# Ordering of the projection phase's final `q_out` store against the triangle phase, on the SP and Vector queues

A Trainium2 kernel in raw Bass, reviewed for correctness before it was run.

## The reference

~~~python
import numpy as np
import jax
import jax.numpy as jnp
def _softmax(x, axis=-1):
    return jax.nn.softmax(x, axis=axis)
def _gelu(x):
    return jax.nn.gelu(x, approximate=True)
def _silu(x):
    return jax.nn.silu(x)
def _sigmoid(x):
    return jax.nn.sigmoid(x)
def _layernorm(x, axis=-1, eps=1e-05):
    m = jnp.mean(x, axis=axis, keepdims=True)
    v = jnp.var(x, axis=axis, keepdims=True)
    return (x - m) / jnp.sqrt(v + eps)
def _scatter_add(tgt, idx, src, axis=0):
    return tgt.at[idx].add(src)
def _segment_sum(src, seg, n):
    return jax.ops.segment_sum(src, seg, n)
kernel_name = 'mk_metaformer_d1_conv_nhwc256_r2_0e5ce5'
def setup_inputs(seed: int=0):
    np.random.seed(seed)
    _w = jnp.asarray
    def _rec_inputs():
        import jax
        import jax.numpy as jnp
        _gk = jax.random.key(seed)
        x = -9.26e-05 + 0.9999 * jax.random.normal(jax.random.fold_in(_gk, 1), (1, 192, 192, 128), jnp.float32)
        return x
    x = _rec_inputs()
    def _L0_conv_setup():
        import jax, jax.numpy as jnp
        import numpy as np
        EC = 128
        C = 64
        B, N = (1, 192)
        def _ln(x, g, b, eps=1e-05):
            m = x.mean(-1, keepdims=True)
            v = x.var(-1, keepdims=True)
            return (x - m) / jnp.sqrt(v + eps) * g + b
        key = jax.random.key(seed)
        ks = jax.random.split(key, 16)
        s = 0.02
        d = {'z': jax.random.normal(ks[0], (B, N, N, EC), jnp.float32), 'l_pair': jax.random.normal(ks[1], (B, N, N, EC), jnp.float32), 'protein_pair': jax.random.normal(ks[2], (B, N, N, EC), jnp.float32), 'inter_pair': jax.random.normal(ks[3], (B, N, N, EC), jnp.float32), 'z_mask': jnp.ones((B, N, N), jnp.float32), 'ln_g': jnp.ones((EC,), jnp.float32), 'ln_b': jnp.zeros((EC,), jnp.float32), 'lnc_g': jnp.ones((C,), jnp.float32), 'lnc_b': jnp.zeros((C,), jnp.float32), 'Wg1': s * jax.random.normal(ks[4], (EC, C), jnp.float32), 'bg1': jnp.zeros((C,), jnp.float32), 'Wg2': s * jax.random.normal(ks[5], (EC, C), jnp.float32), 'bg2': jnp.zeros((C,), jnp.float32), 'Wg3': s * jax.random.normal(ks[6], (EC, C), jnp.float32), 'bg3': jnp.zeros((C,), jnp.float32), 'W1': s * jax.random.normal(ks[7], (EC, C), jnp.float32), 'b1': jnp.zeros((C,), jnp.float32), 'W2': s * jax.random.normal(ks[8], (EC, C), jnp.float32), 'b2': jnp.zeros((C,), jnp.float32), 'W3': s * jax.random.normal(ks[9], (EC, C), jnp.float32), 'b3': jnp.zeros((C,), jnp.float32), 'Wend': s * jax.random.normal(ks[10], (EC, EC), jnp.float32), 'bend': jnp.zeros((EC,), jnp.float32), 'Wsum': s * jax.random.normal(ks[11], (C, EC), jnp.float32), 'bsum': jnp.zeros((EC,), jnp.float32)}
        return d
    _L0_conv_all = _L0_conv_setup()
    _L0_conv_in = {k: v for k, v in _L0_conv_all.items() if k in ('l_pair', 'protein_pair', 'inter_pair', 'z_mask', 'ln_g', 'ln_b', 'lnc_g', 'lnc_b', 'Wg1', 'bg1', 'Wg2', 'bg2', 'Wg3', 'bg3', 'W1', 'b1', 'W2', 'b2', 'W3', 'b3', 'Wend', 'bend', 'Wsum', 'bsum')}
    del _L0_conv_all
    def _L0_ffn_setup():
        import math
        import jax, jax.numpy as jnp
        import numpy as np
        CAPACITY_FACTOR = 1.25
        TOP_K = 2
        LN_EPS = 1e-05
        def _layer_norm(x, gamma, beta):
            mu = jnp.mean(x, axis=-1, keepdims=True)
            var = jnp.var(x, axis=-1, keepdims=True)
            return (x - mu) * jax.lax.rsqrt(var + LN_EPS) * gamma + beta
        key = jax.random.key(seed)
        ks = jax.random.split(key, 4)
        B, S, D, F, E = (8, 2048, 128, 256, 8)
        x = jax.random.normal(ks[0], (B, S, D), dtype=jnp.float32)
        Wr = jax.random.normal(ks[1], (D, E), dtype=jnp.float32) / np.sqrt(D)
        br = jnp.zeros((E,), jnp.float32)
        W1 = jax.random.normal(ks[2], (E, D, F), dtype=jnp.float32) / np.sqrt(D)
        b1 = jnp.zeros((E, F), jnp.float32)
        W2 = jax.random.normal(ks[3], (E, F, D), dtype=jnp.float32) / np.sqrt(F)
        b2 = jnp.zeros((E, D), jnp.float32)
        gamma = jnp.ones((D,), jnp.float32)
        beta = jnp.zeros((D,), jnp.float32)
        return {'x': x, 'Wr': Wr, 'br': br, 'W1': W1, 'b1': b1, 'W2': W2, 'b2': b2, 'gamma': gamma, 'beta': beta}
    _L0_ffn_all = _L0_ffn_setup()
    _L0_ffn_in = {k: v for k, v in _L0_ffn_all.items() if k in ('Wr', 'br', 'W1', 'b1', 'W2', 'b2', 'gamma', 'beta')}
    del _L0_ffn_all
    return {'x': x, 'L0_conv_l_pair': _L0_conv_in['l_pair'], 'L0_conv_protein_pair': _L0_conv_in['protein_pair'], 'L0_conv_inter_pair': _L0_conv_in['inter_pair'], 'L0_conv_z_mask': _L0_conv_in['z_mask'], 'L0_conv_ln_g': _L0_conv_in['ln_g'], 'L0_conv_ln_b': _L0_conv_in['ln_b'], 'L0_conv_lnc_g': _L0_conv_in['lnc_g'], 'L0_conv_lnc_b': _L0_conv_in['lnc_b'], 'L0_conv_Wg1': _L0_conv_in['Wg1'], 'L0_conv_bg1': _L0_conv_in['bg1'], 'L0_conv_Wg2': _L0_conv_in['Wg2'], 'L0_conv_bg2': _L0_conv_in['bg2'], 'L0_conv_Wg3': _L0_conv_in['Wg3'], 'L0_conv_bg3': _L0_conv_in['bg3'], 'L0_conv_W1': _L0_conv_in['W1'], 'L0_conv_b1': _L0_conv_in['b1'], 'L0_conv_W2': _L0_conv_in['W2'], 'L0_conv_b2': _L0_conv_in['b2'], 'L0_conv_W3': _L0_conv_in['W3'], 'L0_conv_b3': _L0_conv_in['b3'], 'L0_conv_Wend': _L0_conv_in['Wend'], 'L0_conv_bend': _L0_conv_in['bend'], 'L0_conv_Wsum': _L0_conv_in['Wsum'], 'L0_conv_bsum': _L0_conv_in['bsum'], 'L0_ffn_Wr': _L0_ffn_in['Wr'], 'L0_ffn_br': _L0_ffn_in['br'], 'L0_ffn_W1': _L0_ffn_in['W1'], 'L0_ffn_b1': _L0_ffn_in['b1'], 'L0_ffn_W2': _L0_ffn_in['W2'], 'L0_ffn_b2': _L0_ffn_in['b2'], 'L0_ffn_gamma': _L0_ffn_in['gamma'], 'L0_ffn_beta': _L0_ffn_in['beta']}
def reference(x, L0_conv_l_pair, L0_conv_protein_pair, L0_conv_inter_pair, L0_conv_z_mask, L0_conv_ln_g, L0_conv_ln_b, L0_conv_lnc_g, L0_conv_lnc_b, L0_conv_Wg1, L0_conv_bg1, L0_conv_Wg2, L0_conv_bg2, L0_conv_Wg3, L0_conv_bg3, L0_conv_W1, L0_conv_b1, L0_conv_W2, L0_conv_b2, L0_conv_W3, L0_conv_b3, L0_conv_Wend, L0_conv_bend, L0_conv_Wsum, L0_conv_bsum, L0_ffn_Wr, L0_ffn_br, L0_ffn_W1, L0_ffn_b1, L0_ffn_W2, L0_ffn_b2, L0_ffn_gamma, L0_ffn_beta):
    import jax
    import jax.numpy as jnp
    def _L0_conv_ref(z, l_pair, protein_pair, inter_pair, z_mask, ln_g, ln_b, lnc_g, lnc_b, Wg1, bg1, Wg2, bg2, Wg3, bg3, W1, b1, W2, b2, W3, b3, Wend, bend, Wsum, bsum):
        import jax, jax.numpy as jnp
        import numpy as np
        EC = 128
        C = 64
        B, N = (1, 192)
        def _ln(x, g, b, eps=1e-05):
            m = x.mean(-1, keepdims=True)
            v = x.var(-1, keepdims=True)
            return (x - m) / jnp.sqrt(v + eps) * g + b
        zn = _ln(z, ln_g, ln_b)
        zm = z_mask[..., None]
        pp = _ln(protein_pair, ln_g, ln_b)
        lp = _ln(l_pair, ln_g, ln_b)
        ip = _ln(inter_pair, ln_g, ln_b)
        gate_proj = lambda x, Wg, bg, W, b: jax.nn.sigmoid(x @ Wg + bg) * (x @ W + b)
        ab1 = gate_proj(zn, Wg1, bg1, W1, b1) * zm
        ab2 = gate_proj(zn, Wg2, bg2, W2, b2) * zm
        ab3 = gate_proj(zn, Wg3, bg3, W3, b3) * zm
        pp = gate_proj(pp, Wg2, bg2, W2, b2)
        lp = gate_proj(lp, Wg1, bg1, W1, b1)
        ip = gate_proj(ip, Wg1, bg1, W1, b1)
        g = jax.nn.sigmoid(zn @ Wend + bend)
        block = jnp.einsum('bikc,bkjc->bijc', pp, ab1) + jnp.einsum('bikc,bjkc->bijc', ab2, lp) + ab3 * ip
        out = g * (_ln(block, lnc_g, lnc_b) @ Wsum + bsum) * zm
        return out
    def _L0_ffn_ref(x, Wr, br, W1, b1, W2, b2, gamma, beta):
        import math
        import jax, jax.numpy as jnp
        import numpy as np
        CAPACITY_FACTOR = 1.25
        TOP_K = 2
        LN_EPS = 1e-05
        def _layer_norm(x, gamma, beta):
            mu = jnp.mean(x, axis=-1, keepdims=True)
            var = jnp.var(x, axis=-1, keepdims=True)
            return (x - mu) * jax.lax.rsqrt(var + LN_EPS) * gamma + beta
        B, S, D = x.shape
        E = Wr.shape[1]
        N = B * S
        K = TOP_K
        logits = jnp.mean(x, axis=1) @ Wr + br
        routing_weights = jax.nn.softmax(logits, axis=-1)
        capacity = float(math.ceil(N * CAPACITY_FACTOR / E))
        expected_loads = routing_weights.sum(axis=0) * (N / B)
        scale = jnp.where(expected_loads > capacity, capacity / expected_loads, 1.0)
        routing_weights = jax.nn.softmax(routing_weights * scale, axis=-1)
        rw_tok = jnp.broadcast_to(routing_weights[:, None, :], (B, S, E)).reshape(N, E)
        top_w, top_i = jax.lax.top_k(rw_tok, K)
        top_w = jax.nn.softmax(top_w, axis=-1)
        xf = x.reshape(N, D)
        h = jax.nn.gelu(jnp.einsum('nd,edf->enf', xf, W1) + b1[:, None, :], approximate=False)
        y = jnp.einsum('enf,efd->end', h, W2) + b2[:, None, :]
        w_dense = jnp.zeros((N, E), x.dtype).at[jnp.arange(N)[:, None], top_i].add(top_w)
        out = jnp.einsum('ne,end->nd', w_dense, y).reshape(B, S, D)
        out = _layer_norm(out + x, gamma, beta)
        return out
    def _gn(v, G=32, eps=1e-05):
        B_, H_, W_, C_ = v.shape
        g = v.reshape(B_, H_, W_, G, C_ // G)
        m = jnp.mean(g, axis=(1, 2, 4), keepdims=True)
        s = jnp.var(g, axis=(1, 2, 4), keepdims=True)
        return ((g - m) / jnp.sqrt(s + eps)).reshape(v.shape)
    def _ln_c(v, eps=1e-06):
        m = jnp.mean(v, axis=-1, keepdims=True)
        s = jnp.var(v, axis=-1, keepdims=True)
        return (v - m) / jnp.sqrt(s + eps)
    def _ln_t(v, eps=1e-05):
        m = jnp.mean(v, axis=-1, keepdims=True)
        s = jnp.var(v, axis=-1, keepdims=True)
        return (v - m) / jnp.sqrt(s + eps)
    def _to_tokens(v):
        B_, H_, W_, C_ = v.shape
        return v.reshape(B_, H_ * W_, C_)
    def _from_tokens(t, like):
        return t.reshape(like.shape)
    x = x + _L0_conv_ref(_ln_c(x), L0_conv_l_pair, L0_conv_protein_pair, L0_conv_inter_pair, L0_conv_z_mask, L0_conv_ln_g, L0_conv_ln_b, L0_conv_lnc_g, L0_conv_lnc_b, L0_conv_Wg1, L0_conv_bg1, L0_conv_Wg2, L0_conv_bg2, L0_conv_Wg3, L0_conv_bg3, L0_conv_W1, L0_conv_b1, L0_conv_W2, L0_conv_b2, L0_conv_W3, L0_conv_b3, L0_conv_Wend, L0_conv_bend, L0_conv_Wsum, L0_conv_bsum)
    t = _to_tokens(x)
    t = t + _L0_ffn_ref(_ln_t(t), L0_ffn_Wr, L0_ffn_br, L0_ffn_W1, L0_ffn_b1, L0_ffn_W2, L0_ffn_b2, L0_ffn_gamma, L0_ffn_beta)
    x = _from_tokens(t, x)
    return x
_drawn_inputs = setup_inputs
def setup_inputs(seed=0):
    import zlib
    import numpy as np
    out = dict(_drawn_inputs(seed))
    spreads = {'L0_conv_ln_g': (1.0, 0.6),
     'L0_conv_ln_b': (0.0, 0.363),
     'L0_conv_lnc_g': (1.0, 0.6),
     'L0_conv_lnc_b': (0.0, 0.8),
     'L0_conv_bg1': (0.0, 2.0),
     'L0_conv_bg2': (0.0, 0.8),
     'L0_conv_bg3': (0.0, 2.0),
     'L0_conv_b1': (0.0, 0.1),
     'L0_conv_b2': (0.0, 0.1),
     'L0_conv_b3': (0.0, 2.0),
     'L0_conv_bend': (0.0, 0.8),
     'L0_conv_bsum': (0.0, 0.1),
     'L0_ffn_br': (0.0, 0.1),
     'L0_ffn_b1': (0.0, 0.369),
     'L0_ffn_b2': (0.0, 0.28),
     'L0_ffn_gamma': (1.0, 0.2),
     'L0_ffn_beta': (0.0, 0.1)}
    factors = {'L0_conv_l_pair': 3.866,
     'L0_conv_protein_pair': 4.023,
     'L0_conv_inter_pair': 8.0,
     'L0_conv_Wg1': 8.0,
     'L0_conv_Wg2': 8.0,
     'L0_conv_Wg3': 34.923,
     'L0_conv_W3': 21.996,
     'L0_conv_Wend': 5.034,
     'L0_ffn_Wr': 8.0}
    for name, (base, spread) in spreads.items():
        noise = np.random.default_rng([zlib.crc32(name.encode()), seed]).standard_normal(out[name].shape)
        drawn = base * np.exp(spread * noise) if base else spread * noise
        out[name] = jnp.asarray(drawn.astype(out[name].dtype))
    for name, factor in factors.items():
        out[name] = (out[name] * factor).astype(out[name].dtype)
    return out
~~~

## The kernel before

This version failed with a data race:

~~~text
RaceCondition: Single-core race (core 0)
WRITE(tri) without proper synchronization with prior op READ(q_out) that updates stored_q to 192, but this WRITE only waited on stored_q >= 176. The prior op is SDMA packets on HWDGE queue of SP (qSPDynamicHW) engines 0,1,2,3,4,5,6,7,8,9,10,11,12,13,14,15 (#336 on engine 0).
Prior Instruction I-245 :  SP DMACopy wait:S[q_made]>=72 out=[dt.float32@scratch_q_set+2162688:[[1536, 128], [1, 1536]]] in=[dt.float32@q_out_set:[[1536, 128], [1, 1536]]] queue=qSPDynamicHW mode=Copy oob_is_err=True cce_op=AluOpType.bypass single_packet=False ant_dge_precooked=True  update:S[stored_q]+=16
Current Instruction I-5104 : DVE TensorCopy wait:S[summed_b]>=1 out=[dt.float32@tri_set:[[18432, 128], [1536, 12], [64, 16]]] in=[dt.float32@psO_b_set:[[2048, 128], [1, 192]]] 
~~~

Parts that the change does not touch are left out, as marked.

~~~python
from contextlib import ExitStack
import concourse.bass as bass
from concourse import mybir
F32 = mybir.dt.float32
F32R = mybir.dt.float32r
I32 = mybir.dt.int32
ALU = mybir.AluOpType
ACT = mybir.ActivationFunctionType
AX = mybir.AxisListType
P = 128
N = 192
CH = 128
HID = 64
BLOCK_A = 16
HALF_A = BLOCK_A // 2
NBLK = N // BLOCK_A
LOW = BLOCK_A
HIGH = HALF_A
TPB = LOW + HIGH
NB_HIGH = N - P
CC = 8
NCG = HID // CC
TOKENS = N * N
EXPERTS = 8
FF = 256
NCHUNK = 2 * FF // P
CAPACITY = -(-TOKENS * 5 // (4 * EXPERTS))
EPS5 = 1e-5
EPS6 = 1e-6
RSQRT_MAGIC = 0x5F3759DF
CHUNKS = ((0, 8), (8, 16), (16, 24))
# ... lines 32 to 35 left out
LOAD_COUNT = 16 * (2 + 2)
# ... lines 37 to 56 left out
LN_STEPS = 17
# ... lines 58 to 87 left out
def setup_parts(nc, d, s, ctx, ps):
    sb = lambda name, shape, dt=F32: ctx.enter_context(nc.sbuf_tensor(name, shape, dt))
    sem = lambda name: ctx.enter_context(nc.semaphore(name))
# ... lines 91 to 174 left out
PASSES = (("x", 3, 2), ("pp", 1, 4), ("lp", 1, 4), ("ip", 1, 4))
GROUPS_A = []
# ... lines 177 to 179 left out
NG_A = len(GROUPS_A)
PASS_END = [max(i for i, g in enumerate(GROUPS_A) if g[0] == s_) + 1 for s_ in range(len(PASSES))]
STATS_A = [[] for _ in range(NG_A)]
COEFS_A = [[] for _ in range(NG_A)]
# ... lines 184 to 186 left out
QG = TPB // 4
AT_X, AT_PP, AT_LP, AT_IP = 0, PASS_END[0], PASS_END[1], PASS_END[2]
# ... lines 189 to 198 left out
OPERANDS = ("pp_low", "ab1_low", "ab1_high", "ab2_low", "lp_low", "mov_high", "sta_high")
# ... lines 200 to 207 left out
N_LOADS = 8
def project_phase(nc, d, s):
    with ExitStack() as ctx:
        sb = lambda name, shape, dt=F32: ctx.enter_context(nc.sbuf_tensor(name, shape, dt))
        sem = lambda name: ctx.enter_context(nc.semaphore(name))
# ... lines 213 to 224 left out
        psT = ctx.enter_context(nc.psum_tensor("psT_a", [P, 2, 512], F32))
        psZ = ctx.enter_context(nc.psum_tensor("psZ_a", [P, 3, 2, 512], F32))
# ... lines 227 to 231 left out
        gated, masked, multiplied = sem("gated"), sem("masked"), sem("multiplied")
        stored = [sem("stored_ab"), sem("stored_pp"), sem("stored_lp"), s["stored_q"]]
        setup = setup_parts(nc, d, s, ctx, psZ[:].rearrange("p a b c -> p (a b) c"))
        setup_sync, setup_scalar, setup_gpsimd, setup_vector, setup_tensor, mask_made = setup
# ... lines 236 to 247 left out
        def loops(eng, body):
            body(0, False)
            with eng.Fori(1, NBLK - 1) as n:
                body(n, False)
            body(NBLK - 1, True)
        @block.sync
        def _(sp):
# ... lines 255 to 263 left out
            def body(n, last):
                for i in range(len(PASSES)):
# ... lines 266 to 277 left out
                    else:
                        if last:
                            load_operands(N - BLOCK_A, N, NBLK)
                        sp.wait_ge(q_made, QG * (n + 1))
                        sp.dma_start(d["s_q"][bass.ds(n, 1)].rearrange("o p c -> (o p) c"),
                                     q_out[:].rearrange("p t c -> p (t c)")).then_inc(stored[3], 16)
            body(0, False)
            with sp.Fori(1, NBLK - 1) as n:
                body(n, False)
            load_operands(0, N - BLOCK_A, NBLK - 1)
            body(NBLK - 1, True)
        def norm(wait, engine_op, sem_out, n, G, which, last):
            if ahead(G, 3, last) is None:
# ... lines 291 to 327 left out
        def _(pool):
            def op(x, r, b):
                return nc.gpsimd.tensor_scalar(x, x, r, b, ALU.mult, ALU.add)
            def wait(sem, value):
                wait_by_event(pool, sem, value, pool_passed)
            def times_ab3(n, g):
                if g == 0:
                    need(pool, stored[3], 16 * n)
                pool.wait_ge(multiplied, NG_A * n + AT_IP + g + 1)
                tiles = slice(4 * g, 4 * g + 4)
                nc.gpsimd.tensor_tensor(q_out[:, tiles, :], ip_prod[:, g % 4, :].rearrange("p (t c) -> p t c", t=4),
                                        ab3[:, tiles, :], ALU.mult).then_inc(q_made, 1)
            def body(n, last):
                for G, (i, g, t0, size) in enumerate(GROUPS_A):
                    norm(wait, op, normed_pool, n, G, pool_tiles, last)
                    if i == 0:
                        pool.wait_ge(gated, NG_A * n + G + 1)
                        gates = sig[:, G % 2, 0:size * 3 * HID].rearrange("p (t c) -> p t c", t=size)
                        zm = s["mask"][:, bass.ds(TPB * n + t0, size)].unsqueeze(2).broadcast_to([P, size, 3 * HID])
                        nc.gpsimd.tensor_tensor(gates, gates, zm, ALU.mult).then_inc(masked, 1)
                    if i == 3 and g >= 2:
                        times_ab3(n, g - 2)
                    if i == 0 and g < 2 and not (isinstance(n, int) and n == 0):
                        times_ab3(n - 1, g + QG - 2)
            setup_gpsimd(pool)
            for G in (-3, -2, -1):
                norm(wait, op, normed_pool, 0, G, pool_tiles, False)
            pool.wait_ge(mask_made, 1)
            loops(pool, body)
            for g in (QG - 2, QG - 1):
                times_ab3(NBLK - 1, g)
        @block.tensor
        def _(pe):
            setup_tensor(pe)
            w = s["w_all"]
            pair1 = w[:, 0:6 * HID].rearrange("p (q k c) -> p q k c", q=2, k=3)
            rhs = [w[:, 0:6 * HID], pair1[:, :, 1, :], pair1[:, :, 0, :], pair1[:, :, 0, :]]
            def turn(n, count, grp):
                i, g, t0, size = grp
                pe.wait_ge(normed_act, NG_A * n + count + 1)
                pe.wait_ge(normed_pool, NG_A * n + count + 1)
                need(pe, copied, NG_A * n + count - 1)
                for j in range(size):
                    ins = nc.tensor.transpose(psT[:, count % 2, j * P:j * P + P], tiles_in[i][:, t0 + j, :], s["ident"][:])
                ins.then_inc(turned, 1)
            def body(n, last):
                for G, (i, g, t0, size) in enumerate(GROUPS_A):
                    nxt = ahead(G, 1, last)
                    if nxt:
                        turn(n, *nxt)
                    pe.wait_ge(copied, NG_A * n + G + 1)
                    need(pe, multiplied, NG_A * n + G - 2)
                    for j in range(size):
                        out = psZ[:, G % 3, j, 0:6 * HID] if i == 0 else psZ[:, G % 3, 0, j * P:j * P + P]
                        ins = nc.tensor.matmul(out, xT[:, G % 2, j * P:j * P + P], rhs[i], start=True, stop=True)
                    ins.then_inc(projected, 1)
            turn(0, 0, GROUPS_A[0])
            pe.wait_ge(mask_made, 1)
            loops(pe, body)
        @block.vector
        def _(dve):
            v = nc.vector
            NP = len(PASSES)
            steps = LN_STEPS + 1
            def stats_of(n, i, tiles):
                if tiles[0] == 0:
                    dve.wait_ge(loaded[i], LOAD_COUNT * (n + 1))
                for t in tiles:
                    ins = v.bn_stats(stats[i][:, t, :], tiles_in[i][:, t, :])
                if tiles[-1] == TPB - 1:
                    ins.then_inc(statted, 1)
            def coef_step(n, i, step):
                before = steps * (NP * n + i)
                mulv, addv = (1.0 + EPS5, EPS5 * EPS6) if i == 0 else (1.0, EPS5)
                if step == 0:
                    dve.wait_ge(statted, NP * n + i + 1)
                    if i == 0:
                        need(dve, turned, NG_A * (n - 1) + PASS_END[0])
                if step < LN_STEPS:
                    ln_step(nc, dve, step, own, before, stats[i], work, CH, mulv, addv, coef[i][:, 0, :], coef[i][:, 1, :])
                elif step == LN_STEPS:
                    dve.wait_ge(own, before + LN_STEPS)
                    v.tensor_scalar(coef[i][:, 1, :], coef[i][:, 1, :], 1.0, None, ALU.add).then_inc(own, 1)
                else:
                    dve.wait_ge(own, before + steps)
                    v.tensor_copy(s["coef_x"][:, :, bass.ds(TPB * n, TPB)] if i == 0 else coef_spare[:],
                                  coef[i][:]).then_inc(coefs_ready, 1)
            def body(n, last):
                for G, (i, g, t0, size) in enumerate(GROUPS_A):
                    coefs, tiles = COEFS_A[G], STATS_A[G]
                    for k in range(max(len(coefs), len(tiles))):
                        if k < len(coefs) and not (last and coefs[k][1]):
                            coef_step(n + coefs[k][1], coefs[k][0], coefs[k][2])
                        if k < len(tiles) and not (last and tiles[k][1]):
                            stats_of(n + tiles[k][1], tiles[k][0], [tiles[k][2]])
                    if i == 0:
                        dve.wait_ge(masked, (TPB // 2) * n + g + 1)
                    else:
                        dve.wait_ge(gated, NG_A * n + G + 1)
                    if g == 0 and i < 3:
                        need(dve, stored[i], 48 * n)
                    if i == 0 and g % 2 == 0:
                        need(dve, q_made, QG * (n - 1) + g // 2 + 1)
                    if i == 3:
                        need(dve, q_made, QG * n + g - 3)
                    if i < 3:
                        out = low_out[i][:, :, t0:t0 + size, :] if t0 < LOW else high_out[i][:, :, t0 - LOW:t0 - LOW + size, :]
                        out = out.rearrange("p g a c -> p a g c")
                    gate = sig[:, G % 2, :]
                    if i == 0:
                        z = psZ[:, G % 3, :, :]
                        gate = gate.rearrange("p (t c) -> p t c", t=size)
                        v.tensor_tensor(out, z[:, :, 0:2 * HID].rearrange("p t (g c) -> p t g c", c=CC),
                                        gate[:, :, 0:2 * HID].rearrange("p t (g c) -> p t g c", c=CC), ALU.mult)
                        v.tensor_tensor(ab3[:, t0:t0 + size, :], z[:, :, 2 * HID:3 * HID], gate[:, :, 2 * HID:3 * HID],
                                        ALU.mult).then_inc(multiplied, 1)
                    else:
                        z = psZ[:, G % 3, 0, :].rearrange("p (t c) -> p t c", t=size)[:, :, 0:HID]
                        gate = gate[:, 0:size * HID].rearrange("p (t c) -> p t c", t=size)
                        if i < 3:
                            v.tensor_tensor(out, z.rearrange("p t (g c) -> p t g c", c=CC),
                                            gate.rearrange("p t (g c) -> p t g c", c=CC), ALU.mult).then_inc(multiplied, 1)
                        else:
                            prod = ip_prod[:, g % 4, :].rearrange("p (t c) -> p t c", t=size)
                            v.tensor_tensor(prod, z, gate, ALU.mult).then_inc(multiplied, 1)
            stats_of(0, 0, list(range(TPB)))
            for k in range(steps + 1):
                coef_step(0, 0, k)
            setup_vector(dve)
            stats_of(0, 1, list(range(TPB)))
            loops(dve, body)
def mix_buffers(s):
    shared = s["shared"][:].rearrange("p k a c -> p (k a c)")
    X, Q = 2 * TPB * CH, TPB * HID
    return (shared[:, 0:X].rearrange("p (r t c) -> p r t c", r=2, t=TPB),
            shared[:, X:X + Q].rearrange("p (t c) -> p t c", t=TPB),
            shared[:, X + Q:X + Q + 8 * CH].rearrange("p (r t c) -> p r t c", r=4, t=2))
def load_q(eng, d, s, n, k):
    lo, hi = CHUNKS[k]
    eng.dma_start(mix_buffers(s)[1][:, lo:hi, :].rearrange("p t c -> p (t c)"),
                  d["s_q"][bass.ds(n, 1), :, lo * HID:hi * HID].rearrange("o p c -> (o p) c")).then_inc(s["loaded_q"][k], 16)
def triangle_phase(nc, d, s):
    with ExitStack() as ctx:
        sb = lambda name, shape, dt=F32: ctx.enter_context(nc.sbuf_tensor(name, shape, dt))
        sem = lambda name: ctx.enter_context(nc.semaphore(name))
        sets = [s["operands"], {name: sb(name + "1", [P, N, CC]) for name in OPERANDS}]
        pp_low, ab1_low, ab1_high, ab2_low, lp_low, mov_high, sta_high = ([b[name] for b in sets] for name in OPERANDS)
        ab1T = sb("ab1T", [P, 2, N])
        psT = ctx.enter_context(nc.psum_tensor("psT_b", [P, 2, 512], F32))
        psO = ctx.enter_context(nc.psum_tensor("psO_b", [P, 4, 512], F32))
        loaded = s["operands_loaded"]
        turned, copied, summed, taken = sem("turned_b"), sem("copied_b"), sem("summed_b"), sem("taken_b")
        block = ctx.enter_context(nc.Block())
        def loops(eng, body):
            body(0, False)
            with eng.Fori(1, NCG // 2 - 1) as m:
                body(m, False)
            body(NCG // 2 - 1, True)
        @block.sync
        def _(sp):
            def body(m, last):
                for par in range(2):
                    g = 2 * m + par
                    need(sp, summed, CC * (g - 2) + CC if not isinstance(m, int) or m > 0 else 0)
                    if isinstance(m, int) and g == 0:
                        continue
                    for dst, src in group_loads(sets[par], d, g, 0, N):
                        sp.dma_start(dst, src).then_inc(loaded[par], 16)
            loops(sp, body)
            sp.wait_ge(summed, CC * (NCG - 1))
            sp.wait_ge(s["stored_q"], 16 * NBLK)
            for k in range(len(CHUNKS)):
                load_q(sp, d, s, 0, k)
            for p in range(2):
                for k, ch in enumerate(CHUNKS):
                    load_tiles(sp, mix_buffers(s)[0][:, p], d["x"], p, s["loaded_x"][p][k], ch)
        @block.tensor
        def _(pe):
            ident = s["ident"]
            def turn(m, par, c):
                C = CC * par + c
                if c == 0:
                    pe.wait_ge(loaded[par], 16 * N_LOADS * (m + 2 - par))
                need(pe, copied, 2 * CC * m + C - 1)
                lo, hi, t = ab1_low[par], ab1_high[par], psT[:, C % 2, :]
                nc.tensor.transpose(t[:, 0:P], lo[:, 0:P, c], ident[:])
                nc.tensor.transpose(t[:, P:N], hi[0:64, 0:P, c], ident[0:64, 0:64])
                nc.tensor.transpose(t[0:64, N:N + P], lo[:, P:N, c], ident[:])
                nc.tensor.transpose(t[0:64, N + P:2 * N], hi[0:64, P:N, c], ident[0:64, 0:64]).then_inc(turned, 1)
            def body(m, last):
                for C in range(2 * CC):
                    par, c = divmod(C, CC)
                    if C + 1 < 2 * CC:
                        turn(m, *divmod(C + 1, CC))
                    elif not last:
                        turn(m + 1, 0, 0)
                    pe.wait_ge(copied, 2 * CC * m + C + 1)
                    need(pe, taken, 2 * CC * m + C - 3)
                    out = psO[:, C % 4, :]
                    steps = ((ab1T[:, C % 2, :], pp_low[par][:, :, c]), (lp_low[par][:, :, c], ab2_low[par][:, :, c]),
                             (sta_high[par][:, :, c], mov_high[par][:, :, c]))
                    for k, (sta, mov) in enumerate(steps):
                        nc.tensor.matmul(out[:, 0:N], sta[:, 0:P], mov, start=(k == 0), stop=(k == 2))
                    for h in range(2):
                        for k, (sta, mov) in enumerate(steps):
                            part = mov.rearrange("p (n u) -> p n u", u=BLOCK_A)[:, :, HALF_A * h:HALF_A * h + HALF_A]
                            ins = nc.tensor.matmul(out[64 * h:64 * h + 64, N:N + N // 2], sta[:, P:N], part,
                                                   start=(k == 0), stop=(k == 2))
                    ins.then_inc(summed, 1)
            turn(0, 0, 0)
            loops(pe, body)
        @block.scalar
        def _(act):
            def body(m, last):
                for C in range(2 * CC):
                    par, c = divmod(C, CC)
                    act.wait_ge(turned, 2 * CC * m + C + 1)
                    need(act, summed, 2 * CC * m + C - 1)
                    nc.scalar.copy(ab1T[:, C % 2, :], psT[:, C % 2, 0:N])
                    nc.scalar.copy(sta_high[par][0:64, :, c], psT[0:64, C % 2, N:2 * N]).then_inc(copied, 1)
            loops(act, body)
        @block.vector
        def _(dve):
            tri = s["tri"][:].rearrange("p (n u) c -> p n u c", u=TPB)
            def body(m, last):
                for C in range(2 * CC):
                    dve.wait_ge(summed, 2 * CC * m + C + 1)
                    src = psO[:, C % 4, :]
                    at = bass.ds(2 * CC * m + C, 1)
                    nc.vector.tensor_copy(tri[:, :, 0:LOW, at].rearrange("p n u o -> p n (u o)"),
                                          src[:, 0:N].rearrange("p (n u) -> p n u", u=LOW))
                    nc.vector.tensor_copy(tri[:, :, LOW:TPB, at].rearrange("p n u o -> p n (u o)"),
                                          src[:, N:N + N // 2].rearrange("p (n u) -> p n u", u=HIGH)).then_inc(taken, 1)
            loops(dve, body)
PAIRS = TPB // 2
CHUNK_OF = [k for k, (lo, hi) in enumerate(CHUNKS) for _ in range(lo, hi)]
CHUNK_DMAS = (1, 1, 2)
def mix_phase(nc, d, s):
    with ExitStack() as ctx:
        sb = lambda name, shape, dt=F32: ctx.enter_context(nc.sbuf_tensor(name, shape, dt))
        sem = lambda name: ctx.enter_context(nc.semaphore(name))
        x_in, q_in, xh = mix_buffers(s)
        x2 = sb("x2_c", [P, 2, TPB, CH])
        coef_x, coef_t = sb("coef_x_now", [P, 2, 2, TPB]), sb("coef_t", [P, 2, 2, TPB])
        coef_2 = sb("coef_2_now", [P, 2, 2, TPB])
        tri_n = sb("tri_n", [P, 4, 2, HID])
        xT, gate, y = sb("xT_c", [P, 2, 3 * P]), sb("end_gate", [P, 2, 2, CH]), sb("y_c", [P, 2, 2, CH])
        stats_t, stats_x = sb("stats_t", [P, 2, TPB, 6]), sb("stats_x2", [P, 2, TPB, 6])
        work = sb("work_c", [P, 6, TPB])
        psT = ctx.enter_context(nc.psum_tensor("psT_c", [P, 2, 512], F32))
        psZ = ctx.enter_context(nc.psum_tensor("psZ_c", [P, 2, 512], F32))
        psW = ctx.enter_context(nc.psum_tensor("psW_c", [P, 2, 512], F32))
        chunk_sems = lambda name: [sem(f"{name}_{k}") for k in range(len(CHUNKS))]
        loaded_q, loaded_x = s["loaded_q"], s["loaded_x"]
        stored = [chunk_sems(f"stored_x2{par}") for par in range(2)]
        coefx_ready, normed_act, normed_pool = sem("coefx_ready"), sem("normed_act_c"), sem("normed_pool_c")
        tri_normed, turned, copied, projected, gated, tri_projected = (
            sem(k) for k in ("tri_normed_dve", "turned_c", "copied_c", "projected_c", "gated_c", "tri_projected"))
        tri_normed_act = sem("tri_normed_act")
        added, statted_t, statted_x, pool_passed = sem("added"), sem("statted_t"), sem("statted_x"), sem("pool_passed_c")
        stepped_t, stepped_x, coefst_ready, coefs2_ready = (
            sem(k) for k in ("stepped_t", "stepped_x2", "coefst_ready", "coefs2_ready"))
        y_made, x2_made, routed = sem("y_made"), sem("x2_made"), sem("routed")
        block = ctx.enter_context(nc.Block())
        ROUTE_FROM = 10
        PEELED = 2
        def loops(eng, slot, tail=0):
            for par in range(2):
                for j in range(PAIRS):
                    slot(0, par, j)
            with eng.Fori(1, NBLK // 2 - PEELED) as m:
                for par in range(2):
                    for j in range(PAIRS):
                        slot(m, par, j)
            for m in range(NBLK // 2 - PEELED, NBLK // 2):
                for par in range(2):
                    for j in range(PAIRS):
                        slot(m, par, j)
            for j in range(tail):
                slot(NBLK // 2, j // PAIRS, j % PAIRS)
        def there(m, par):
            return not isinstance(m, int) or 0 <= 2 * m + par < NBLK
        def after(m, par, j, k):
            if j + k >= PAIRS:
                m, par, j = (m, 1, j - PAIRS) if par == 0 else (m + 1, 0, j - PAIRS)
            return (m, par, j + k) if there(m, par) else None
        def next_block(m, par):
            return (m, 1) if par == 0 else (m + 1, 0)
        def last_block(m, par):
            return (m, 0) if par == 1 else (m - 1, 1)
        def to_add(m, par, j):
            if isinstance(m, int) and (m, par) == (0, 0):
                block = (0, 1) if j < PAIRS // 2 else (1, 0)
                return [block + (2 * j % PAIRS + i,) for i in range(2)]
            return [(m + 1, par, j)] if there(m + 1, par) else []
        @block.sync
        def _(sp):
            for k, (lo, hi) in enumerate(CHUNKS):
                sp.wait_ge(added, hi // 2)
                load_q(sp, d, s, 1, k)
            def slot(m, par, j):
                n = 2 * m + par
                for am, apar, pair in to_add(m, par, j):
                    k = CHUNK_OF[2 * pair]
                    if 2 * pair + 2 == CHUNKS[k][1] and there(*next_block(am, apar)):
                        sp.wait_ge(added, PAIRS * (2 * am + apar) + pair + 1)
                        load_q(sp, d, s, 2 * am + apar + 1, k)
                for k, (lo, hi) in enumerate(CHUNKS):
                    if j == hi // 2 - 1:
                        sp.wait_ge(x2_made, PAIRS * n + hi // 2)
                        sp.dma_start(d["s_x2"][bass.ds(n, 1), :, lo * CH:hi * CH].rearrange("o p c -> (o p) c"),
                                     x2[:, par, lo:hi, :].rearrange("p t c -> p (t c)")).then_inc(stored[par][k], 16)
                        if there(m + 1, par):
                            load_tiles(sp, x_in[:, par], d["x"], n + 2, loaded_x[par][k], (lo, hi))
            loops(sp, slot)
            for par in range(2):
                for k in range(len(CHUNKS)):
                    sp.wait_ge(stored[par][k], 16 * NBLK // 2)
        def norm_x(wait, op, sem_out, m, par, j, which):
            n, t = 2 * m + par, 2 * j + which
            k = CHUNK_OF[t]
            if j == 0:
                wait(coefx_ready, n + 1)
            if 2 * j == CHUNKS[k][0]:
                wait(loaded_x[par][k], 16 * CHUNK_DMAS[k] * (m + 1))
            if not isinstance(m, int) or PAIRS * n + j > 3:
                wait(turned, PAIRS * n + j - 3)
            op(xh[:, j % 4, which, :], x_in[:, par, t, :], coef_x[:, par, 0, t:t + 1], coef_x[:, par, 1, t:t + 1]
               ).then_inc(sem_out, 1)
        def norm_tri(eng, op, sem_out, m, par, j, which):
            n, t = 2 * m + par, 2 * j + which
            if j == 0:
                eng.wait_ge(coefst_ready, n + 1)
            need(eng, turned, PAIRS * n + j - 3)
            op(tri_n[:, j % 4, which, :], s["tri"][:, bass.ds(TPB * n + t, 1), :].rearrange("p o c -> p (o c)"),
               coef_t[:, par, 0, t:t + 1], coef_t[:, par, 1, t:t + 1]).then_inc(sem_out, 1)
        @block.scalar
        def _(act):
            def op(out, x, r, b):
                return nc.scalar.activation(out, x, ACT.Identity, bias=b, scale=r)
            def copy_turned(m, par, j):
                c = PAIRS * (2 * m + par) + j
                act.wait_ge(turned, c + 1)
                need(act, tri_projected, c - 1)
                nc.scalar.copy(xT[:, j % 2, :], psT[:, j % 2, 0:3 * P]).then_inc(copied, 1)
            def slot(m, par, j):
                c = PAIRS * (2 * m + par) + j
                three, one = after(m, par, j, 3), after(m, par, j, 1)
                if three:
                    norm_x(act.wait_ge, op, normed_act, *three, 0)
                    norm_tri(act, op, tri_normed_act, *three, 0)
                if one:
                    copy_turned(*one)
                act.wait_ge(projected, c + 1)
                need(act, y_made, c - 1)
                nc.scalar.activation(gate[:, j % 2], psZ[:, j % 2, 0:2 * CH].rearrange("p (t c) -> p t c", t=2),
                                     ACT.Sigmoid).then_inc(gated, 1)
            for j in range(3):
                norm_x(act.wait_ge, op, normed_act, 0, 0, j, 0)
                norm_tri(act, op, tri_normed_act, 0, 0, j, 0)
            copy_turned(0, 0, 0)
            loops(act, slot)
        @block.gpsimd
        def _(pool):
            def op(out, x, r, b):
                return nc.gpsimd.tensor_scalar(out, x, r, b, ALU.mult, ALU.add)
            def wait(sem, value):
                wait_by_event(pool, sem, value, pool_passed)
            def add_q(m, par, j):
                n, k = 2 * m + par, CHUNK_OF[2 * j]
                if 2 * j == CHUNKS[k][0]:
                    pool.wait_ge(loaded_q[k], 16 * (n + 1))
                pair = s["tri"][:, bass.ds(TPB * n + 2 * j, 2), :]
                nc.gpsimd.tensor_tensor(pair, pair, q_in[:, 2 * j:2 * j + 2, :], ALU.add).then_inc(added, 1)
            def slot(m, par, j):
                n = 2 * m + par
                three = after(m, par, j, 3)
                if three:
                    norm_x(wait, op, normed_pool, *three, 1)
                for pair in to_add(m, par, j):
                    add_q(*pair)
                k = CHUNK_OF[2 * j]
                pool.wait_ge(y_made, PAIRS * n + j + 1)
                if 2 * j == CHUNKS[k][0]:
                    need(pool, stored[par][k], 16 * m)
# ... lines 713 to 862 left out
def route_phase(nc, d, s):
    with ExitStack() as ctx:
        sb = lambda name, shape, dt=F32: ctx.enter_context(nc.sbuf_tensor(name, shape, dt))
        sem = lambda name: ctx.enter_context(nc.semaphore(name))
        E = EXPERTS
# ... lines 868 to 880 left out
        ps = ctx.enter_context(nc.psum_tensor("ps_route", [P, 4, 512], F32))
# ... lines 882 to 943 left out
        def _(dve):
            chain = Chain(dve, own)
            v = nc.vector
            L = chain.link
# ... lines 948 to 1004 left out
GROUPS_D = TPB // 4
def ffn_phase(nc, d, s):
    with ExitStack() as ctx:
        sb = lambda name, shape, dt=F32: ctx.enter_context(nc.sbuf_tensor(name, shape, dt))
        sem = lambda name: ctx.enter_context(nc.semaphore(name))
# ... lines 1010 to 1016 left out
        psT = ctx.enter_context(nc.psum_tensor("psT_d", [P, 2, 512], F32))
        psH = ctx.enter_context(nc.psum_tensor("psH_d", [P, NCHUNK, 512], F32))
        psY = ctx.enter_context(nc.psum_tensor("psY_d", [P, 2, 512], F32))
# ... lines 1020 to 1027 left out
        NG = GROUPS_D
        def loops(eng, slot, tail=0):
            for n in range(2):
                for g in range(NG):
                    slot(n, g, False)
            with eng.Fori(2, NBLK - 1) as n:
                for g in range(NG):
                    slot(n, g, False)
            for g in range(NG):
                slot(NBLK - 1, g, True)
            for g in range(tail):
                slot(NBLK, g, True)
        def back(n, g, k):
            if g >= k:
                return (n, g - k) if not isinstance(n, int) or n < NBLK else None
            return None if isinstance(n, int) and n == 0 else (n - 1, g - k + NG)
        def following(n, g, last, k=1):
            if g + k < NG:
                return (n, g + k) if not isinstance(n, int) or n < NBLK else None
            return None if last else (n + 1, g + k - NG)
        @block.sync
        def _(sp):
# ... lines 1050 to 1070 left out
            loops(sp, slot)
            store(NBLK - 1, 1)
            store(NBLK - 1, 2)
            for k in range(len(CHUNKS)):
                sp.wait_ge(stored[k], 16 * CHUNK_DMAS[k] * NBLK)
        @block.scalar
        def _(act):
# ... lines 1078 to 1088 left out
            def slot(n, g, last):
                if not (isinstance(n, int) and n == NBLK):
                    for f in range(NCHUNK):
                        act.wait_ge(raised, NCHUNK * (NG * n + g) + f + 1)
# ... lines 1093 to 1133 left out
        def _(pool):
            def spread(row):
                return row.unsqueeze(1).broadcast_to([P, 4, CH])
            def slot(n, g, last):
                four = back(n, g, 4)
                if four:
                    m, h = four
                    pool.wait_ge(u_made, NG * m + h + 1)
                    nc.gpsimd.tensor_tensor(u[:, h % 2], u[:, h % 2], spread(s["gamma"][:]), ALU.mult).then_inc(scaled, 1)
                if not (isinstance(n, int) and n == NBLK):
                    k = CHUNK_OF[4 * g]
                    pool.wait_ge(normed, NG * n + g + 1)
# ... lines 1146 to 1154 left out
        def _(dve):
# ... lines 1156 to 1190 left out
            def slot(n, g, last):
                one, two, four = (back(n, g, k) for k in (1, 2, 4))
                nxt, nxt2 = following(n, g, last), following(n, g, last, 2)
                for step in range(LN_STEPS):
# ... lines 1195 to 1202 left out
                    if step == 11 and nxt:
                        split_low(*nxt)
                if not (isinstance(n, int) and n == NBLK):
                    dve.wait_ge(lowered, NG * n + g + 1)
                    dve.wait_ge(xb_made, NG * n + g + 1)
# ... lines 1208 to 1211 left out
def metaformer_kernel(nc, x, l_pair, protein_pair, inter_pair, z_mask, ln_g, ln_b, lnc_g, lnc_b, Wg1, bg1, Wg2, bg2,
# ... lines 1213 to 1218 left out
    scratch = lambda name, shape: nc.dram_tensor(name, shape, F32, kind="Internal").ap()
    d["s_ab"] = scratch("scratch_ab", (N, 2 * NCG, N * CC))
    d["s_pp"] = scratch("scratch_pp", (N, NCG, N * CC))
    d["s_lp"] = scratch("scratch_lp", (N, NCG, N * CC))
    d["s_q"] = scratch("scratch_q", (NBLK, P, TPB * HID))
    d["s_x2"] = scratch("scratch_x2", (NBLK, P, TPB * CH))
    with ExitStack() as ctx:
        s = {}
        for name, shape in (("ident", [P, P]), ("ones", [P, P]), ("w_all", [P, 6 * HID + CH]), ("ws2", [P, 2 * CH]),
                            ("mask", [P, NBLK * TPB]), ("coef_x", [P, 2, NBLK * TPB]), ("coef_2", [P, 2, NBLK * TPB]),
                            ("w1", [P, 2 * FF]), ("w2", [P, NCHUNK, CH]), ("b1", [P, NCHUNK]), ("b2", [P, CH]),
                            ("gamma", [P, CH]), ("beta", [P, CH])):
            s[name] = ctx.enter_context(nc.sbuf_tensor(name, shape, F32))
        for name in ("w1_high", "w1_low"):
            s[name] = ctx.enter_context(nc.sbuf_tensor(name, [P, 2 * FF], F32R))
        s["x2"] = ctx.enter_context(nc.sbuf_tensor("x2_d", [P, TPB, CH], F32))
        s["x2_loaded"] = [ctx.enter_context(nc.semaphore(f"loaded_d_{k}")) for k in range(len(CHUNKS))]
        s["stored_q"], s["normed_d"] = (ctx.enter_context(nc.semaphore(k)) for k in ("stored_q", "normed_d"))
        s["xh_d"] = ctx.enter_context(nc.sbuf_tensor("xh_d", [P, 2, 4, CH], F32))
        chunk_sems = lambda name: [ctx.enter_context(nc.semaphore(f"{name}_{k}")) for k in range(len(CHUNKS))]
        s["loaded_q"], s["loaded_x"] = chunk_sems("loaded_qc"), [chunk_sems(f"loaded_xc{par}") for par in range(2)]
        s["operands_loaded"] = [ctx.enter_context(nc.semaphore(f"loaded_{k}")) for k in ("even", "odd")]
        s["shared"] = ctx.enter_context(nc.sbuf_tensor("shared", [P, len(OPERANDS), N, CC], F32))
        s["operands"] = {name: s["shared"][:, k] for k, name in enumerate(OPERANDS)}
        project_phase(nc, d, s)
        with nc.sbuf_tensor("tri", [P, NBLK * TPB, HID], F32) as tri:
            s["tri"] = tri
            triangle_phase(nc, d, s)
            with nc.psum_tensor("psR", [P, 512], F32) as psR:
# ... lines 1248 to 1251 left out
_CONV = ['l_pair', 'protein_pair', 'inter_pair', 'z_mask', 'ln_g', 'ln_b', 'lnc_g', 'lnc_b', 'Wg1', 'bg1', 'Wg2', 'bg2',
         'Wg3', 'bg3', 'W1', 'b1', 'W2', 'b2', 'W3', 'b3', 'Wend', 'bend', 'Wsum', 'bsum']
_FFN = ['Wr', 'br', 'W1', 'b1', 'W2', 'b2', 'gamma', 'beta']
_INS = ['x'] + ['L0_conv_' + n for n in _CONV] + ['L0_ffn_' + n for n in _FFN]
def kernel(**inputs):
# ... lines 1257 to 1262 left out
    for name in _INS:
        a = _np.ascontiguousarray(inputs[name])
        arrays[f"in_{name}_dram"] = a
        args.append(nc.dram_tensor(f"in_{name}_dram", a.shape, _mybir.dt.from_np(a.dtype), kind="ExternalInput").ap())
    out = nc.dram_tensor("out_0_dram", (1, N, N, CH), F32, kind="ExternalOutput").ap()
# ... lines 1268 to 1271 left out
~~~

## The change

The projection phase ends with an SP DMA that stores `q_out` to scratch, and the SBUF behind `q_out` is then handed to the triangle phase, whose `tri` tensor lands on it. The change makes the two queues that write recycled SBUF early in the triangle phase wait for that store. SP waits for all twelve stores before it issues any load in the triangle phase, and the Vector engine waits for the same count before its first copy into `tri`. SP's later wait on the same count, ahead of the `load_q` prefetch, is dropped because the earlier one covers it.

~~~diff
--- before.py
+++ after.py
@@ -484,8 +484,9 @@
                 body(m, False)
             body(NCG // 2 - 1, True)
         @block.sync
         def _(sp):
+            sp.wait_ge(s["stored_q"], 16 * NBLK)
             def body(m, last):
                 for par in range(2):
                     g = 2 * m + par
                     need(sp, summed, CC * (g - 2) + CC if not isinstance(m, int) or m > 0 else 0)
@@ -494,9 +495,8 @@
                     for dst, src in group_loads(sets[par], d, g, 0, N):
                         sp.dma_start(dst, src).then_inc(loaded[par], 16)
             loops(sp, body)
             sp.wait_ge(summed, CC * (NCG - 1))
-            sp.wait_ge(s["stored_q"], 16 * NBLK)
             for k in range(len(CHUNKS)):
                 load_q(sp, d, s, 0, k)
             for p in range(2):
                 for k, ch in enumerate(CHUNKS):
@@ -548,8 +548,9 @@
             loops(act, body)
         @block.vector
         def _(dve):
             tri = s["tri"][:].rearrange("p (n u) c -> p n u c", u=TPB)
+            dve.wait_ge(s["stored_q"], 16 * NBLK)
             def body(m, last):
                 for C in range(2 * CC):
                     dve.wait_ge(summed, 2 * CC * m + C + 1)
                     src = psO[:, C % 4, :]
~~~

## The check

The check is the build for the chip, then a run in the instruction-level simulator with its race detector on. The run must end, and the outputs must be finite and agree with the reference within bounds. The ways it can end:

A. it passes
B. a data race: two accesses to the same memory (SBUF, PSUM or DRAM) that nothing orders, a PSUM bank conflict among them
C. a semaphore race: a wait that different increments can meet, or an increment or clear that is not ordered with a wait and can change what the wait sees
D. deadlock or hang: instructions wait on each other for ever, whether the build finds the cycle, the simulator stops, or the run times out
E. NaN or inf turns up in an output or on the way
F. wrong values: finite, but they differ from the reference by more than the check allows
G. a read of memory that was never written or still holds another tile's data, or an access out of bounds
H. the build refuses the kernel: no space, an operand or instruction that the hardware rules do not allow, or a check of the builder such as low-precision accumulation
I. the chip stops the program with an error

## The review, before the run

**The reported pair.** `q_out` is read by the SP DMA that ends `.then_inc(stored[3], 16)`, and `stored[3]` is `s["stored_q"]`. Its bytes are later written by the Vector copies into `tri`. The old Vector path knew only 176, which is the value behind Pool's `need(pool, stored[3], 16 * n)` at n = 11. The new `dve.wait_ge(s["stored_q"], 16 * NBLK)` asks for 192. It precedes the loop on the same in-order queue, so every copy into `tri` follows it.

**Counts.** In projection, SP runs `body(0)`, `Fori(1, 11)` for ten trips, then `body(11)`. That is twelve stores of 16, so 192 is exactly reachable and is the final total. Pool cannot begin block n's product before `16 * n`, so two stores of this semaphore are never in flight together. No partial sum can satisfy the wait.

**Deadlock.** SP has already waited `q_made >= 72` before issuing the last store, so completion needs no further engine. Neither new wait sits ahead of anything that store needs. The semaphore belongs to the outer context, so it survives the end of `project_phase`.

**Other writers of recycled SBUF.**
- `tri` takes 288·64·4 = 73,728 bytes per partition. `sets[1]` takes 7·6,144 = 43,008 and `ab1T` takes 1,536.
- SP loads into `sets[1]` now follow SP's own wait for 192.
- ScalarE writes `sta_high[1]` only after `turned`, which follows `loaded[1]`, which follows SP's wait.
- ScalarE's first write of `ab1T` does not inherit the 192. If allocation follows declaration order, `sets[1]` separates `ab1T` from `tri` by 43,008 bytes. The 6,144-byte `q_out`, which overlaps `tri`, cannot reach it.
- PE writes only PSUM here, and Pool is idle in this phase.

**The other projection stores.** `stored_ab`, `stored_pp` and `stored_lp` feed the last `load_operands(N - BLOCK_A, N, NBLK)`, which reads the rows they write. Its body is not shown. The earlier run got past those DRAM reads without a report, so SP must have waited for the stores. Vector inherits this through `loaded[0]`, `turned`, `copied` and `summed`.

**The removed wait.** `load_q` reads `d["s_q"]` from SP, after the new wait in SP program order. The mix phase's later `load_q` calls are also on SP. Overwriting `sets[0]` is still guarded by `summed >= 56`, the end of group 6, its last user. `mix_buffers` needs 6,144 + 1,536 + 1,024 = 8,704 of `shared`'s 10,752 elements.

**Triangle pipeline past the old stopping point.**
- `psT` has two banks: turn C needs `copied >= C - 1`.
- `psO` has four banks: matmul C needs `taken >= C - 3`. `taken` rides on the second of the two Vector copies.
- `ab1T` has two slots: copy C needs `summed >= C - 1`.
- Reloading a set for group g needs `summed >= 8(g - 1)`, the end of group g − 2.
- `loaded[0]` expects 128·(m + 2), because group 0 is loaded in two pieces. `loaded[1]` expects 128·(m + 1).
- The high-half matmuls start after the low half has closed, so clearing written-bits in the shared bank loses no open sum.

**Mix phase, visible part.** `q_in` reloads wait on `added`, `x_in` reloads wait on `x2_made`, and `x2` reuse waits on `stored[par][k]`. The `to_add` lists stay in range in the peeled trips. `xh` and `tri_n` have four slots guarded by `turned`.

**Build and numerics.** No allocation, shape, dtype or arithmetic changes. The predecessor built and ran into the triangle phase.

**Least trust.** The earlier run stopped at Vector's first `tri` write, so everything after it is unexercised by that report. Large parts of mix, route and FFN are not shown. A second race exposed by the same early prefetching is the main remaining risk. The repaired edge itself is closed.

A 82%, B 8%, C 2%, D 2%, E 1%, F 3%, G 1%, H 1%, I 0%.

Forecast: A.

## The result

The version passed the check.

## Why

**The reported pair.** The last SP store reads `q_out` and raises `stored_q` to 192. The Vector copy that waits for `summed_b` at 1 then writes `tri` over the same bytes. In that run Vector was known to be past only 176. That value fits Pool's `need(pool, stored[3], 16 * n)` at n = 11, passed on through `q_made`.

The new `dve.wait_ge(s["stored_q"], 16 * NBLK)` stands before the Vector loop, so every copy into `tri` comes after 192.

**Why Vector needs its own wait.** SP's wait alone does not cover the first copies. In the triangle body SP skips group 0 (`if isinstance(m, int) and g == 0:` then `continue`), because `load_operands` issues that group during the projection phase.

The chain for group 0 is `loaded[0]`, `turned`, `copied`, `summed`, and for its first seven channels none of it passes SP's new wait; PE's eighth sum comes after its wait for `loaded[1]`. By this reading, a version with only SP's wait would keep the reported race; that was not run.

**The count.** SP stores `q_out` once per block: one peeled block, ten loop trips and one peeled block, which is 12 × 16 = 192.
- A wait of `16 * (NBLK - 1)` is 176, which is what Vector already knew, so the race would stay.
- A wait above 192 would never be met.
- Pool waits for `16 * n` before it overwrites `q_out` for block n, and SP waits for `QG * (n + 1)` products before storing, which is 72 at the end. So two stores of this semaphore are never in flight together, and early increments of a later store cannot fill in for an earlier one.

**No cycle.** SP passes `q_made` at 72 and issues the last store before it reaches its new wait. Vector's part in those products also precedes its own wait. At SP's wait only the DMA's completion is outstanding. At Vector's wait SP's store may be outstanding too, and it needs nothing further from Vector.

**The moved SP wait.** It now precedes every triangle load into `sets[1]`. `load_q` still comes later on the same queue, so its read of `d["s_q"]` is still ordered after the stores. The retained `sp.wait_ge(summed, CC * (NCG - 1))` is 56. That is the end of group 6, the last user of `sets[0]`, whose memory `load_q` overwrites. Dropping that line as well would let the prefetch land on operands still being read.

**ScalarE.** Its first `ab1T` write belongs to group 0 and does not wait for 192. It is safe only if `ab1T` does not lie on `q_out`. The report shows that `q_out` overlaps `tri`, and `sets[1]` is declared between `tri` and `ab1T`; no address is printed.

**What the evidence settles.** The earlier run failed on this pair, and the run with both waits passed, so the change as a whole removes the race. No run has only one of the two waits, so the runs do not show what SP's earlier wait adds; it may be precaution. The pass covers the phases after the old stopping point, including those not reprinted, without showing which line orders each access there.

## On a chip

The Trainium skill's page "DMA: Bandwidth & Descriptors" says that only the full count of a DMA's increments means all its data has landed; the wait for 192 meets this, because 192 is the total of all twelve `q_out` stores. How large the numerical differences are on a chip, and what time the earlier SP wait costs, nothing shown settles.

## The review in hindsight

The forecast was right. Two steps decided it: matching 176 to Pool's wait at n = 11 and 192 to twelve stores of 16, and seeing that the Vector wait precedes the whole loop. The check that SP issues the last store before it waits closed off the deadlock.

One useful point is missing. The review treats the two waits side by side and does not say that group 0 is loaded before SP's new wait. That is why the reported pair needs the Vector wait itself and would not be closed through SP and `loaded[0]`.

The `ab1T` argument rests on allocation following declaration order. The review marked that as a condition; the pass is consistent with it but does not print the layout.

## What to carry to other kernels

When SBUF passes from one phase to the next, look for each DMA that may still be reading the old tensor, and check that every queue that writes the new one is ordered after that DMA's read, for example by its own wait for the DMA's full semaphore count or through a chain that passes one. A wait left over from the old phase's loop can be one trip short, as 176 against 192 here. A wait on the loading queue orders what that queue issues after it and the work that depends on that; it does not reach work fed by loads issued before it, so check whether the first group was prefetched earlier. When a later wait is removed because an earlier one covers it, confirm that both are on the same queue and semaphore, that the earlier count is at least as high, and that nothing clears the semaphore or needs a newer increment in between.
